# A change to a kernel

A Trainium2 kernel in raw Bass for eight cores. Each change is traced through the code before it is run; then its result is given, and at the end why.

## The inputs

From the reference program:

~~~python
kernel_name = 'mk_sandwich_d1_jaxref_2048_fb4429'
def setup_inputs(seed: int = 0):
    np.random.seed(seed)
    _w = jnp.asarray
    def _L0_attn_setup():
        import jax, jax.numpy as jnp
        import numpy as np
        DIM = 2048
        HEADS = 32
        WINDOW = 8
        B = 4
        N = 197
        def _local_mask(w, n):
            i = jnp.arange(n)[:, None]
            j = jnp.arange(n)[None, :]
            d = jnp.abs(i - j).astype(jnp.float32)
            in_win = (j >= i - w) & (j < i + w)
            return jnp.where(in_win, (w - d / 2.0) / w, 0.0)
        key = jax.random.key(seed)
        k1, k2, k3, k4 = jax.random.split(key, 4)
        x = jax.random.normal(k1, (B, N, DIM), dtype=jnp.float32)
        qkv_w = jax.random.normal(k2, (3 * DIM, DIM), dtype=jnp.float32) * 0.02
        proj_w = jax.random.normal(k3, (DIM, DIM), dtype=jnp.float32) * 0.02
        proj_b = jax.random.normal(k4, (DIM,), dtype=jnp.float32) * 0.02
        return {'x': x, 'qkv_w': qkv_w, 'proj_w': proj_w, 'proj_b': proj_b}
    _L0_attn_in = _L0_attn_setup()
    def _L0_ffn_setup():
        import jax, jax.numpy as jnp
        import numpy as np
        D_IN = 2048
        D_OUT = 2048
        EPS = 1e-05
        key = jax.random.key(seed)
        k_x, k_w = jax.random.split(key)
        x = jax.random.normal(k_x, (8, 2048, D_IN), dtype=jnp.float32)
        weight = jax.random.normal(k_w, (D_OUT, D_IN), dtype=jnp.float32)
        gamma = jnp.ones((D_OUT,), dtype=jnp.float32)
        beta = jnp.zeros((D_OUT,), dtype=jnp.float32)
        ln_weight = jnp.ones((D_IN,), dtype=jnp.float32)
        ln_bias = jnp.zeros((D_IN,), dtype=jnp.float32)
        return {'x': x, 'weight': weight, 'gamma': gamma, 'beta': beta, 'ln_weight': ln_weight, 'ln_bias': ln_bias}
    _L0_ffn_in = _L0_ffn_setup()
    _d = {
        "L0_attn_x": _L0_attn_in["x"],
        "L0_attn_qkv_w": _L0_attn_in["qkv_w"],
        "L0_attn_proj_w": _L0_attn_in["proj_w"],
        "L0_attn_proj_b": _L0_attn_in["proj_b"],
        "L0_ffn_weight": _L0_ffn_in["weight"],
        "L0_ffn_gamma": _L0_ffn_in["gamma"],
        "L0_ffn_beta": _L0_ffn_in["beta"],
        "L0_ffn_ln_weight": _L0_ffn_in["ln_weight"],
        "L0_ffn_ln_bias": _L0_ffn_in["ln_bias"],
    }
    _x0 = _d["L0_attn_x"]
    _d["L0_attn_x"] = jax.random.normal(jax.random.fold_in(jax.random.key(seed), 1), (1, 8192, 2048), dtype=_x0.dtype)
    del _x0
    return _d
~~~

## The kernel

This version passes the check below. Parts that the changes do not touch are left out, as marked.

~~~python
import numpy as np
import ml_dtypes
import concourse.bass as bass
import concourse.mybir as mybir
from concourse.bass_utils import run_bass_kernel_spmd
F32 = mybir.dt.float32
BF16 = mybir.dt.bfloat16
FP8 = mybir.dt.float8e4
U8 = mybir.dt.uint8
AF = mybir.ActivationFunctionType
ALU = mybir.AluOpType
AX = mybir.AxisListType
D = 2048
HD = 64
NCORES = 8
OWN = 1024
HALO = 8
NT = 8
TOK = OWN + 2 * HALO
KWIN = 144
KG = 347
WRAP = 32
BAND = WRAP + 16
SW = NT * BAND
PAIRS = 32
NEG = -1.0e30
EPS = 1e-5
SEQ = 8192
NB = 512
HALFW = 8 * NB
FULLW = 16 * NB
VROW = 8 * 128
V_ITEMS = ([(0, vt) for vt in range(8)] + [(0, 8)] + [(1, vt) for vt in range(8)]
           + [(2, vt) for vt in range(8)] + [(2, 8)] + [(3, vt) for vt in range(8)])
STEPS = 64
ACT_APPLIES = (0, 5, 7)
LEAD = 1
FFN0 = 1 + NT - LEAD
SLOTS = FFN0 + NT
NBANK = 8
HS = 1024
ATT_STRIPS = 27
class Count:
    def __init__(self, nc, name):
        self.sem = nc.alloc_semaphore(name)
        self.n = 0
    def on(self, inst):
        self.n += 1
        inst.then_inc(self.sem, 1)
        return self.n
def build_program():
    nc = bass.Bass("TRN2", target_bir_lowering=False)
    x_hbm = nc.dram_tensor("x_shard", [OWN + 2 * HALO, D], F32, kind="ExternalInput").ap()
    qk_strips = nc.dram_tensor("qk_strips", [32, 128, 16, 128], F32, kind="ExternalInput").ap()
    v_w = nc.dram_tensor("v_w", [4, 4, 128, 4 * NB], F32, kind="ExternalInput").ap()
    proj_wt = nc.dram_tensor("proj_wt", [4, 4, 128, 4 * NB], F32, kind="ExternalInput").ap()
    ffn_wt = nc.dram_tensor("ffn_wt", [D, D], F32, kind="ExternalInput").ap()
    bias_bc = nc.dram_tensor("bias_bc", [3, 128, D], F32, kind="ExternalInput").ap()
    lnwb_bc = nc.dram_tensor("lnwb_bc", [2, 128, D], BF16, kind="ExternalInput").ap()
    masks = nc.dram_tensor("masks", [128, SW], BF16, kind="ExternalInput").ap()
    wrap_in = nc.dram_tensor("wrap_bias", [128, NT * WRAP], BF16, kind="ExternalInput").ap()
    ident_in = nc.dram_tensor("ident", [128, 128], BF16, kind="ExternalInput").ap()
    y_hbm = nc.dram_tensor("y_scratch", [OWN, D], F32, kind="Internal").ap()
    sc_scr = nc.dram_tensor("sc_scr", [1], F32, kind="Internal").ap()
    out_hbm = nc.dram_tensor("out", [OWN, D], F32, kind="ExternalOutput").ap()
    def sem(name):
        return nc.alloc_semaphore(name)
    base = (nc.sbuf_base + 63) // 64 * 64
    at_small = base
# ... lines 70 to 76 left out
    nc.alloc_sbuf_tensor("arena", [128, at_f + size_f - nc.sbuf_base], U8)
    def place(name, cols, dtype, at, rows=128):
        return nc.alloc_sbuf_tensor_at(name, [rows, cols], dtype, offset=at)
    ident = place("identb", 128, BF16, at_small)
# ... lines 81 to 84 left out
    soft = place("soft", 48, F32, at_small + 2176)
    scalev = place("scalev", 1, F32, at_small + 2368)
    colmax = place("colmax", 1, F32, at_small + 2400)
    srow = place("srow", 1, F32, at_small + 2432, rows=1)
    epsv = place("epsv", 1, F32, at_small + 2464)
    eps2 = place("eps2", 1, F32, at_small + 2496)
    attnT = place("attnT", 16 * OWN, BF16, at_attn)
    vwbf = place("vwbf", 2 * FULLW, BF16, at_attn)
    projb = place("projb", D, F32, at_lnp)
    warm = place("warm", 1, F32, at_small + 2592)
    fin = place("fin", 16, F32, at_small + 2528)
    Wp = place("Wp", 4 * FULLW, BF16, at_wp)
    xbuf = place("xbuf", 3 * D, F32, at_wp)
    xbuf3 = place("xbuf3", D, F32, at_f)
    xbuf4 = place("xbuf4", D, F32, at_f + 40960)
    xhalo = place("xhalo", D, F32, at_f + 51840, rows=2 * HALO)
    lnbf = place("lnbf", 2 * D, BF16, at_wp + 24576)
    lnT = place("lnT", 16 * TOK, BF16, at_lnT)
    VTOK = place("VTOK", 16 * VROW, BF16, at_v)
    Wf = place("Wf", 16 * VROW * 2, FP8, at_v)
    fwstage = place("fwstage", 2 * HS, F32, at_f)
    wbf = place("wbf", 4 * D, BF16, at_f + 8192)
    VB = place("VB", 3 * NT * 128, BF16, at_f + 24576)
    wstrip = place("wstrip", 3 * 8 * WRAP, F32, at_f + 30720)
    pn = place("pn", 2 * 8 * WRAP, BF16, at_f + 33792)
    VH = place("VH", D, BF16, at_f + 36352, rows=2 * HALO)
# ... lines 111 to 113 left out
    QT = place("QT", 2 * OWN, BF16, at_f + 51840)
# ... lines 115 to 120 left out
    junk = place("junk", D, BF16, at_f + 65536)
# ... lines 122 to 125 left out
    gam = place("gam", D, F32, at_wp)
    bet = place("bet", D, F32, at_wp + 8192)
# ... lines 128 to 130 left out
    xnT4 = attnT[:].rearrange("p (m c s) -> p m s c", c=128, s=4)
# ... lines 132 to 135 left out
    banks = [nc.alloc_psum_tensor(f"bank{i}", [128, NB], F32) for i in range(8)]
# ... lines 137 to 161 left out
    def xs(u):
        slot = (u - 1) % 5
        if u == 0:
            return xhalo[:]
        return xbuf[:, slot * D:(slot + 1) * D] if slot < 3 else (xbuf3 if slot == 3 else xbuf4)[:]
    def x_rows(u):
        return 2 * HALO if u == 0 else 128
    def x_applied(u):
        count = len([i for i in range(u + 1) if (i in ACT_APPLIES) == (u in ACT_APPLIES)])
        return (applied_s if u in ACT_APPLIES else applied_v), count
    def ls(u):
        return lnbf[:, u % 2 * D:(u % 2 + 1) * D]
    def mvc(u, i, n=1):
        return mv[:, 4 * u + i:4 * u + i + n]
    def x_evac(u, half):
        src = tpx[half].rearrange("p (k c) -> p k c", c=128)
        parts = [(0, 0, 8), (8, 8 + OWN, 8)] if u == 0 else [(0, 8 + 128 * (u - 1), 128)]
        return [(lnT3[:, half * 8:(half + 1) * 8, do:do + wd], src[:, :, so:so + wd]) for so, do, wd in parts]
    def v_evac(n):
        ng, vt = V_ITEMS[n]
        return (VTOK4[:, 4 * ng:4 * ng + 4, vt, :], vbanks[n % 4][:].rearrange("p (h c) -> p h c", c=128))
    def v_by_dve(n):
        return V_ITEMS[n][1] == 8 or n % 2 == 0
    def v_evacuated(n):
        count = len([i for i in range(n + 1) if v_by_dve(i) == v_by_dve(n)])
        return (v_evv if v_by_dve(n) else v_evs), count
# ... lines 188 to 199 left out
    centred = sem("centred")
# ... lines 201 to 209 left out
    def step(g):
        return 0 <= g < STEPS
    def wslot(n):
        return wbf[:, (n % 4) * D:(n % 4 + 1) * D]
    def qt(ph):
        return QT[:, (ph % 2) * OWN:(ph % 2 + 1) * OWN]
    def ktz(ph):
        return KTz[:, (ph % 2) * 2 * TOK:(ph % 2 + 1) * 2 * TOK].rearrange("p (h c) -> p h c", c=TOK)
    def ts4(H):
        return (tstrip[:, (H % 3) * 8 * BAND:(H % 3 + 1) * 8 * BAND]
                .rearrange("p (i h c) -> p i h c", h=2, c=BAND))
    def ws(H):
        return wstrip[:, (H % 3) * 8 * WRAP:(H % 3 + 1) * 8 * WRAP]
    def ws3(H):
        return ws(H).rearrange("p (u c) -> p u c", c=WRAP)
    def ws4(H):
        return ws(H).rearrange("p (i h c) -> p i h c", h=2, c=WRAP)
    def pns(H):
        return pn[:, (H % 2) * 8 * WRAP:(H % 2 + 1) * 8 * WRAP]
    def dm(H):
        return Dm[:, (H % 2) * 32 * WRAP:(H % 2 + 1) * 32 * WRAP]
    def four(ap, H, n):
        b = 4 * (H % 2)
        return ap[:, b * n:(b + 4) * n].rearrange("p (i c) -> p i c", c=n)[:, :, None, :].broadcast_to([128, 4, 2, n])
    def neg_max(H):
        return soft[:, (H % 2) * 24:(H % 2) * 24 + 8]
    def total(H):
        return soft[:, (H % 2) * 24 + 8:(H % 2) * 24 + 16]
    def rtotal(H):
        return soft[:, (H % 2) * 24 + 16:(H % 2) * 24 + 24]
    def each(ap):
        return ap[:, :, None].broadcast_to([128, 8, WRAP])
    def done_groups(G, half):
        return [n for n in range(5 * STEPS // 4) if step(G) and (16 * n + 15) // 10 == 2 * G + half]
    def o_out(H):
        return (attnT4[:, 4 * (H % 2):4 * (H % 2) + 4, H // 2, :],
                obanks[H % 2][:].rearrange("p (i c) -> p i c", c=128))
    def fw_strip(i):
        return ffn_wt[(i // 2) * 128:(i // 2 + 1) * 128, (i % 2) * HS:(i % 2 + 1) * HS]
    def fw_slot(i):
        return fwstage[:, (i % 2) * HS:(i % 2 + 1) * HS]
    def fw_sign(i):
        return Wf[:, (i // 2) * 2 * VROW + (i % 2) * HS:(i // 2) * 2 * VROW + (i % 2 + 1) * HS]
    lead = [("p", t_, ng) for t_, ng in ((0, 0), (0, 1), (1, 0), (1, 1), (2, 0), (2, 1), (0, 2), (1, 2), (2, 2), (0, 3))]
    rest = [("p", t_, ng) for t_ in range(LEAD, NT) for ng in range(4) if ("p", t_, ng) not in lead]
    ffn = [("f", t_, ng) for t_ in range(NT) for ng in range(4)]
    order = lead + rest + ffn
    gidx = {g: i for i, g in enumerate(order)}
# ... lines 258 to 262 left out
    bank_mm = sem("t_bank_mm")
    evacd = sem("t_evacd")
# ... lines 265 to 283 left out
    y_in = [sem("t_y_in0"), sem("t_y_in1")]
    f_made = sem("t_f_made")
    last_made = sem("t_last_made")
    last_sq = sem("t_last_sq")
    last_y = sem("t_last_y")
    last_mean = sem("t_last_mean")
    last_centred = sem("t_last_centred")
    last_out = sem("t_last_out")
    f_sq = sem("t_f_sq")
    f_bias = sem("t_f_bias")
    f_normed = sem("t_f_normed")
    out_made = sem("t_out_made")
    gam_scaled = sem("t_gam_scaled")
    out_done = [sem(f"t_out_done{i}") for i in range(3)]
    v_own = Count(nc, "v_own")
    g_own = Count(nc, "g_own")
    s_own = Count(nc, "s_own")
    def sc(t_, i, n=1):
        return tst[:, t_ * 16 + i:t_ * 16 + i + n]
    def at(t_):
        return abuf[:, (t_ % 3) * D:(t_ % 3 + 1) * D]
    def xb(t_):
        return xnb[:, (t_ % 2) * D:(t_ % 2 + 1) * D]
    def xt(t_):
        return xnblk[:, (t_ % 2) * D:(t_ % 2 + 1) * D]
    def word_blocks(j, a, b):
        return (attnT4[32 * b:32 * b + 32, j].rearrange("p k c -> p (k c)")
                .rearrange("p (m c) -> p m c", c=512)[:, :, 128 * a:128 * a + 128],
                xt(j)[32 * a:32 * a + 32, 512 * b:512 * b + 512].rearrange("p (m c) -> p m c", c=128))
    def ft(t_):
        return fbuf[:, (t_ % 3) * D:(t_ % 3 + 1) * D]
    def yt(t_):
        return ybuf[:, (t_ % 2) * D:(t_ % 2 + 1) * D]
    def bank(i):
        return mbanks[i % NBANK][:]
    def block(ap, ng):
        return ap[:, ng * NB:(ng + 1) * NB]
    def tail_strips(s):
        return range(31, 32) if s == 1 else range(0)
    lead_strips = {6: (27, 28), 8: (29, 30)}
    def job(j):
        return 0 <= j < NT
    with nc.Block() as blk:
        @blk.sync
        def _(q):
# ... lines 329 to 336 left out
            def load_f(i):
                if i >= 2:
                    q.wait_ge(signed, i - 1)
                    q.wait_ge(amaxed, i - 1)
                q.dma_start(out=fw_slot(i), in_=fw_strip(i)).then_inc(fw_in[i % 2], 16)
            def shift_v(ph):
                if ph >= 3:
                    q.wait_ge(o_mm, 2 * (ph - 2))
                done, to = vb_in[ph % 3], VB4[:, ph % 3]
                for a in range(4):
                    q.dma_start(out=to[32 * a + 16:32 * a + 32], in_=VTOK4[32 * a + 16:32 * a + 32, ph]).then_inc(done, 16)
                for a in range(3):
                    q.dma_start(out=to[32 * a:32 * a + 16], in_=VTOK4[32 * a + 32:32 * a + 48, ph]).then_inc(done, 16)
                q.dma_start(out=to[96:112, 0:7, :], in_=VTOK4[0:16, ph, 1:8, :]).then_inc(done, 16)
                q.dma_start(out=to[96:112, 7, :], in_=VH3[:, ph, :]).then_inc(done, 16)
            load_f(0)
# ... lines 353 to 364 left out
            def turn(j):
                q.wait_ge(xn_blk, j + 1)
                for a in range(2):
                    for b in range(4):
                        to, of = word_blocks(j, a, b)
                        q.dma_start(out=to, in_=of).then_inc(xn_low[j], 16)
            def load_y(t_):
                q.wait_ge(y_out, 16 * (t_ + 1))
                if t_ >= 2:
                    q.wait_ge(out_made, t_ - 1)
                q.dma_start(out=yt(t_), in_=y_hbm[128 * t_:128 * t_ + 128, :]).then_inc(y_in[t_ % 2], 16)
# ... lines 376 to 401 left out
            def load_x(u):
                if u >= 6:
                    g_.wait_ge(*x_applied(u - 5))
                g_.dma_start(out=xs(u), in_=x_hbm[HALO + 128 * (u - 1):HALO + 128 * u, :]).then_inc(x_in[u], 16)
            def load_quarter(i):
                c0 = i * 4 * NB
                g_.dma_start(out=vwbf[:, c0:c0 + 4 * NB], in_=v_w[0, i]).then_inc(vq_in[i], 16)
            def load_v(ng):
                g_.dma_start(out=vwbf[:, (ng % 2) * FULLW:(ng % 2 + 1) * FULLW].rearrange("p (q c) -> p q c", q=4),
                             in_=v_w[ng].rearrange("q p c -> p q c")).then_inc(vw_in[ng - 1], 16)
            def load_strip(n):
                if n >= 4:
                    g_.wait_ge(group_mm, 5 * (n // 2 - 1))
                g_.dma_start(out=wslot(n), in_=qk_strips[n // 2 + 16 * (n % 2)].rearrange("p k c -> p (k c)")
                             ).then_inc(qk_in[n % 4], 16)
            def load_proj(ng):
                g_.dma_start(out=Wp[:, ng * FULLW:(ng + 1) * FULLW].rearrange("p (q c) -> p q c", q=4),
                             in_=proj_wt[ng].rearrange("q p c -> p q c")).then_inc(wp_in[ng], 16)
            def wrap(H):
                g_.wait_ge(masked, H + 1)
                first = g_own.on(g_.tensor_add(ws4(H), ts4(H)[:, :, :, 0:WRAP], four(wrapb, H, WRAP)))
                g_.wait_ge(g_own.sem, first)
                g_.tensor_add(ws4(H)[:, :, :, 0:16], ws4(H)[:, :, :, 0:16], ts4(H)[:, :, :, WRAP:BAND]).then_inc(wrapped, 1)
# ... lines 425 to 449 left out
            def centre(H):
                g_.wait_ge(maxed, H + 1)
                g_.tensor_add(ws3(H), ws3(H), each(neg_max(H))).then_inc(centred, 1)
            def norm(H):
                g_.wait_ge(recip, H + 1)
                if H >= 2:
                    g_.wait_ge(turned, H - 1)
                g_.tensor_mul(pns(H).rearrange("p (u c) -> p u c", c=WRAP), ws3(H), each(rtotal(H))).then_inc(normed, 1)
# ... lines 458 to 480 left out
            def xn_high_blocks(c):
                g_.wait_ge(xn_blk, c + 1)
                for a in range(2, 4):
                    for b in range(4):
                        to, of = word_blocks(c, a, b)
                        g_.dma_start(out=to, in_=of).then_inc(xn_high[c], 16)
            def store_y(j):
                g_.dma_start(out=y_hbm[128 * j:128 * j + 128, :], in_=at(j)).then_inc(y_out, 16)
# ... lines 489 to 512 left out
        def _(t):
            def x_transposes(u):
                t.wait_ge(*x_applied(u))
                rows = x_rows(u)
                for half in range(2):
                    if u:
                        t.wait_ge(tx_v if half == 0 else tx_s, u)
                    for k8 in range(8):
                        kc = half * 8 + k8
                        last = t.transpose(tpx[half][:, k8 * 128:k8 * 128 + rows],
                                           ls(u)[0:rows, kc * 128:(kc + 1) * 128], ident[0:rows, 0:rows])
                    last.then_inc(half_tx, 1)
            def v_bank_free(n):
                if n >= 4:
                    t.wait_ge(*v_evacuated(n - 4))
            def v_part(n, i):
                v_tile(n, 4 * i, 4 * i + 4)
# ... lines 530 to 581 left out
            def scores(H):
# ... lines 583 to 589 left out
                for i in range(4):
                    for a in range(4):
                        c0 = 128 * (b0 + i) + 32 * a
                        last = t.matmul(sbanks[H % 2][32 * a:32 * a + 32, 2 * BAND * i:2 * BAND * (i + 1)],
                                        qt(ph)[:, c0:c0 + 32], ktz(ph)[:, :, c0:c0 + BAND], start=True, stop=True)
                last.then_inc(score_mm, 1)
            def values(H):
                ph = H // 2
# ... lines 598 to 604 left out
                for i in range(4):
                    b = 4 * (H % 2) + i
                    for half, rows in ((0, VTOK4[:, ph, b, :]), (1, VB4[:, ph % 3, b, :])):
                        for h in range(2):
                            last = t.matmul(out[64 * h:64 * h + 64, i, :, 16 * half:16 * half + 16],
                                            rows[:, 64 * h:64 * h + 64],
                                            probs[:, :, 2 * i + h, 16 * half:16 * half + 16], start=True, stop=True)
                last.then_inc(o_mm, 1)
            def tail_mm(i, k0, k1):
                stage, t_, ng = order[i]
                for kc in range(k0, k1):
                    if i < 5 and kc in (0, 14, 15):
                        t.wait_ge(o_ev, 2 * max(kc + 1, 14))
                    if kc == 0:
                        if stage == "p" and t_ < 3:
                            t.wait_ge(wp_in[ng], 16)
                        if i >= NBANK:
                            t.wait_ge(evacd, i - NBANK + 1)
                        elif i == 1 or i == 3:
                            t.wait_ge(k_ev, 45 + k_through[i + 1])
                        elif i == 2:
                            t.wait_ge(q_ev, 32)
                        elif i == 7:
                            t.wait_ge(o_ev, PAIRS)
                        elif i == 4 or i == 5:
                            t.wait_ge(masked, PAIRS + i - 5)
                        elif i == 6:
                            t.wait_ge(o_ev, PAIRS - 1)
                    rhs = (Wp[:, (ng * 16 + kc) * NB:(ng * 16 + kc + 1) * NB] if stage == "p"
                           else Wf[:, kc * 2 * VROW + ng * NB:kc * 2 * VROW + (ng + 1) * NB])
                    lhs = attnT4[:, t_, kc, :] if stage == "p" else xnT4[:, 4 * t_ + kc // 4, kc % 4, :]
                    last = t.matmul(bank(i), lhs, rhs,
                                    start=(kc == 0), stop=(kc == 15))
                if k1 == 16:
                    last.then_inc(bank_mm, 1)
            t.wait_ge(ident_in_sem, 16)
            x_transposes(0)
            x_transposes(1)
            x_transposes(2)
            v_part(0, 0)
            x_transposes(3)
            v_part(1, 0)
            v_part(0, 1)
            v_part(1, 1)
            v_part(2, 0)
# ... lines 650 to 696 left out
            def fill(n0, n1):
                for i, kc in early[n0:n1]:
                    tail_mm(i, kc, kc + 1)
# ... lines 700 to 712 left out
                tail_mm(i, 0, 16)
            for s_ in range(1, SLOTS):
                stage, t_ = ("p", s_ - 1 + LEAD) if s_ < FFN0 else ("f", s_ - FFN0)
                if s_ == FFN0:
                    t.wait_ge(signed, 32)
                if stage == "f":
                    t.wait_ge(xn_low[t_], 128)
                    t.wait_ge(xn_high[t_], 128)
                for ng in range(4):
                    if gidx[(stage, t_, ng)] >= len(lead):
                        tail_mm(gidx[(stage, t_, ng)], 0, 16)
        @blk.scalar
        def _(s):
            def x_copy(u):
                s.wait_ge(half_tx, 2 * u + 2)
                for dst, src in x_evac(u, 1):
                    last = s.copy(dst, src)
                last.then_inc(tx_s, 1)
            def v_copy(n):
                s.wait_ge(tile_mm, n + 1)
                if V_ITEMS[n][1] == 8:
                    if n > 8:
                        s.wait_ge(*v_evacuated(8))
                    for i in range(2):
                        s.copy(vhal[32 * i:32 * i + 2 * HALO, :],
                               vbanks[n % 4][64 + 32 * i:64 + 32 * i + 2 * HALO, :]).then_inc(v_half, 1)
                    return
                dst, src = v_evac(n)
                s.copy(dst, src).then_inc(v_evs, 1)
            def qk_copy(gg):
                ph, gi = divmod(gg, 5)
                is_k, c0, wd = groups[gi]
                s.wait_ge(group_mm, gg + 1)
                if ph >= 2:
                    s.wait_ge(score_mm, 2 * (ph - 1))
                if is_k:
                    s.copy(ktz(ph)[0:64, 0, c0:c0 + wd], qkbanks[gg % 3][0:64, 0:wd])
                    s.copy(ktz(ph)[64:128, 1, c0:c0 + wd], qkbanks[gg % 3][64:128, 0:wd]).then_inc(k_ev, 1)
                else:
                    s.copy(qt(ph)[:, c0 - 8:c0 - 8 + wd], qkbanks[gg % 3][:, 0:wd]).then_inc(q_ev, 1)
            def sign(i):
                if i < ATT_STRIPS:
                    s.wait_ge(o_mm, 2 * (i // 2 + 1))
                s.wait_ge(fw_in[i % 2], 16 * (i // 2 + 1))
                s.activation(fw_sign(i), fw_slot(i), AF.Sign, saturate=False).then_inc(signed, 1)
            def rstd(dst, src, n, ready, eps, scale=1.0):
                s.wait_ge(ready, n)
                s.wait_ge(s_own.sem, s_own.on(s.activation(dst, src, AF.Ln, bias=eps[:], scale=scale)))
                return s.activation(dst, dst, AF.Exp, scale=-0.5)
            def x_rstd(u):
                rstd(mvc(u, 2), mvc(u, 1), u + 1, var_ready, epsv).then_inc(rstd_ready, 1)
            def x_apply(u):
                rows = x_rows(u)
                s.wait_ge(var_ready, u + 1)
                s.wait_ge(s_own.sem, s_own.on(s.activation(mvc(u, 2)[0:rows], mvc(u, 1)[0:rows], AF.Ln,
                                                          bias=epsv[0:rows, :])))
                s.wait_ge(s_own.sem, s_own.on(s.activation(mvc(u, 2)[0:rows], mvc(u, 2)[0:rows], AF.Exp, scale=-0.5)))
                s.wait_ge(s_own.sem, s_own.on(s.activation(mvc(u, 3)[0:rows], mvc(u, 0)[0:rows], AF.Identity,
                                                          scale=mvc(u, 2)[0:rows])))
                if u >= 2:
                    s.wait_ge(half_tx, 2 * (u - 2) + 2)
                s.activation(ls(u)[0:rows, :], xs(u), AF.Identity, scale=mvc(u, 2)[0:rows],
                             bias=mvc(u, 3)[0:rows]).then_inc(applied_s, 1)
            s.wait_ge(consts, 3)
            s.activation(warm[:], warm[:], AF.Exp)
# ... lines 778 to 803 left out
            def expo(H):
                s.wait_ge(centred, H + 1)
                s.activation(ws(H), ws(H), AF.Exp).then_inc(exped, 1)
            def o_copy(H):
                s.wait_ge(o_mm, H + 1)
                dst, src = o_out(H)
                s.copy(dst, src).then_inc(o_ev, 1)
# ... lines 811 to 831 left out
            for n, strips in lead_strips.items():
                s.wait_ge(evacd, n + 1)
                for i in strips:
                    sign(i)
            for s_ in range(1, SLOTS + 1):
                todo = list(tail_strips(s_))
                j, u = s_ - 1, s_ - FFN0 - 1
                if job(j):
                    s.wait_ge(evacd, gidx[("p", j, 3)] + 1)
                    if j:
                        s.wait_ge(y_sq, j)
                    s.activation(junk[:], at(j), AF.Square, accum_out=sc(j, 4)).then_inc(a_sq, 1)
                if s_ == FFN0:
                    s.wait_ge(max_in, 16)
                    s.wait_ge(gb_in[0], 16)
                    s.activation(gam[:], gam[:], AF.Identity, scale=scalev[:]).then_inc(gam_scaled, 1)
                if 0 <= u < NT - 1:
                    s.wait_ge(f_made, u + 1)
# ... lines 850 to 853 left out
                    else:
                        s.wait_ge(f_sq, u)
                    s.activation(junk[:], ft(u), AF.Square, accum_out=sc(u, 14)).then_inc(f_sq, 1)
                if job(j):
                    rstd(sc(j, 7), sc(j, 6), j + 1, a_var, epsv).then_inc(a_rstd, 1)
                for i in todo:
                    sign(i)
                if 0 <= u < NT - 1:
                    rstd(sc(u, 14), sc(u, 14), u + 1, f_var, epsv).then_inc(f_rstd, 1)
                    s.wait_ge(f_bias, u + 1)
                    s.activation(ft(u), ft(u), AF.Identity, bias=sc(u, 15), scale=sc(u, 14)).then_inc(f_normed, 1)
                if u == NT - 2:
                    s.wait_ge(f_sq, NT - 1)
                    for ng in range(4):
                        if ng == 3:
                            s.wait_ge(y_in[(NT - 1) % 2], 16 * ((NT - 1) // 2 + 1))
                            s.activation(yt(NT - 1), yt(NT - 1), AF.Identity, bias=sc(NT - 1, 8), scale=-1.0
                                         ).then_inc(last_y, 1)
                        s.wait_ge(last_made, ng + 1)
                        s.activation(block(junk, ng), block(ft(NT - 1), ng), AF.Square,
                                     accum_out=fin[:, 4 + ng:5 + ng]).then_inc(last_sq, 1)
                if u == NT - 1:
                    s.wait_ge(last_sq, 4)
                    s.wait_ge(f_var, NT)
                    s.wait_ge(s_own.sem, s_own.on(s.activation(fin[:, 11:12], fin[:, 7:8], AF.Ln, bias=fin[:, 12:13],
                                                              scale=1.0 / D)))
                    s.activation(fin[:, 11:12], fin[:, 11:12], AF.Exp, scale=-0.5).then_inc(f_rstd, 1)
                    s.wait_ge(last_mean, 1)
                    for ng in (2, 3):
                        s.activation(block(ft(u), ng), block(ft(u), ng), AF.Identity,
                                     bias=fin[:, 13:14]).then_inc(last_centred, 1)
                if job(j):
                    s.wait_ge(y_made, j + 1)
                    s.wait_ge(a_sq, j + 1)
                    if job(u):
                        s.wait_ge(f_sq, u + 1)
                    s.activation(junk[:], at(j), AF.Square, accum_out=sc(j, 10)).then_inc(y_sq, 1)
                    rstd(sc(j, 12), sc(j, 12), j + 1, y_var, eps2, 1.0 + EPS).then_inc(y_rstd, 1)
        @blk.vector
        def _(v):
            def then(inst):
                v.wait_ge(v_own.sem, v_own.on(inst))
            def x_stats(u):
                rows = x_rows(u)
                v.wait_ge(x_in[u], 32 if u == 0 else 16)
                for c in range(4):
                    done = v_own.on(v.bn_stats(bnst[0:rows, 24 * u + 6 * c:24 * u + 6 * c + 6],
                                               xs(u)[:, c * NB:(c + 1) * NB]))
                v.wait_ge(v_own.sem, done)
                if u not in ACT_APPLIES:
                    v.bn_aggr(mvc(u, 0, 2)[0:rows], bnst[0:rows, 24 * u:24 * u + 24]).then_inc(var_ready, 1)
                    return
                then(v.bn_aggr(mvc(u, 0, 2)[0:rows], bnst[0:rows, 24 * u:24 * u + 24]))
                v.tensor_scalar(mvc(u, 0)[0:rows], mvc(u, 0)[0:rows], -1.0, None, ALU.mult).then_inc(var_ready, 1)
            def x_apply(u):
                if u >= 2:
                    v.wait_ge(half_tx, 2 * (u - 2) + 2)
                v.wait_ge(rstd_ready, len([i for i in range(u + 1) if i not in ACT_APPLIES]))
                v.tensor_scalar(ls(u), xs(u), mvc(u, 0), mvc(u, 2), ALU.subtract, ALU.mult).then_inc(applied_v, 1)
            def x_copy(u):
                v.wait_ge(half_tx, 2 * u + 1)
                for dst, src in x_evac(u, 0):
                    last = v.tensor_copy(dst, src)
                last.then_inc(tx_v, 1)
            def v_copy(n):
                ng, vt = V_ITEMS[n]
                v.wait_ge(tile_mm, n + 1)
                if vt == 8:
                    for i in range(2):
                        v.wait_ge(v_half, 2 * (n // 16) + i + 1)
                        rows = slice(32 * i, 32 * i + 2 * HALO)
                        last = v.tensor_add(VH[:, (ng + i) * NB:(ng + i + 1) * NB], vbanks[n % 4][rows, :], vhal[rows, :])
                    last.then_inc(v_evv, 1)
                    return
                dst, src = v_evac(n)
                v.tensor_copy(dst, src).then_inc(v_evv, 1)
            def mask(H):
                if H >= 3:
                    v.wait_ge(wrapped, H - 2)
                v.wait_ge(score_mm, H + 1)
                v.tensor_mul(ts4(H), sbanks[H % 2][:, 0:8 * BAND].rearrange("p (i h c) -> p i h c", h=2, c=BAND),
                             four(maskm, H, BAND)).then_inc(masked, 1)
            def amax(i):
                v.wait_ge(fw_in[i % 2], 16 * (i // 2 + 1))
                v.reduce_max(amaxc[:, i:i + 1], fw_slot(i), axis=AX.X,
                             apply_absolute_value=True).then_inc(amaxed, 1)
# ... lines 940 to 976 left out
            def top(H):
                v.wait_ge(wrapped, H + 1)
                v.reduce_max(neg_max(H), ws3(H), axis=AX.X, negate=True).then_inc(maxed, 1)
            def sums(H):
                v.wait_ge(exped, H + 1)
                then(v.reduce_sum(total(H), ws3(H), axis=AX.X))
                v.reciprocal(rtotal(H), total(H)).then_inc(recip, 1)
            def turn(H):
                v.wait_ge(normed, H + 1)
                if H >= 2:
                    v.wait_ge(o_mm, H - 1)
                for a in range(4):
                    rows = slice(32 * a, 32 * a + 32)
                    last = v.transpose(dm(H)[rows, 256 * a:256 * a + 256], pns(H)[rows, :])
                last.then_inc(turned, 1)
# ... lines 992 to 1012 left out
            def evac(t_, ng):
                i = gidx[("p", t_, ng)]
                v.wait_ge(bank_mm, i + 1)
                v.scalar_tensor_tensor(at(t_)[:, ng * NB:(ng + 1) * NB], bank(i), 1.0,
                                       projb[:, ng * NB:(ng + 1) * NB], ALU.mult, ALU.add,
                                       accum_out=sc(t_, ng)).then_inc(evacd, 1)
            def evac_ffn(t_, ng):
                i = gidx[("f", t_, ng)]
                if ng == 0 and t_ >= 3:
                    v.wait_ge(out_done[t_ % 3], 16 * (t_ // 3))
                v.wait_ge(bank_mm, i + 1)
                v.tensor_mul(ft(t_)[:, ng * NB:(ng + 1) * NB], bank(i),
                             gam[:, ng * NB:(ng + 1) * NB]).then_inc(evacd, 1)
            def stats_of(total_, squares, mean, var, sq_sem, n, var_sem):
                then(v.tensor_scalar(mean, total_, 1.0 / D, None, ALU.mult))
                then(v.tensor_mul(total_, mean, mean))
                v.wait_ge(sq_sem, n)
                v.tensor_scalar(var, squares, 1.0 / D, total_, ALU.mult, ALU.subtract).then_inc(var_sem, 1)
            v.wait_ge(projb_in, 16)
            for n, (stage, t_, ng) in enumerate(lead):
# ... lines 1033 to 1036 left out
            v.wait_ge(lnp_in[1], 16)
            for s_ in range(1, SLOTS + 1):
                j, c, u, p = s_ - 1, s_ - 2, s_ - FFN0, s_ - FFN0 - 1
                def take(ng):
                    if s_ < FFN0:
                        if ng == 0 and s_ >= 3:
                            v.wait_ge(y_out, 16 * (s_ - 2))
                        if ("p", s_, ng) not in lead:
                            evac(s_, ng)
                    elif s_ < SLOTS:
                        evac_ffn(u, ng)
                    if u == NT - 1:
                        v.wait_ge(evacd, gidx[("f", u, ng)] + 1)
                        v.scalar_tensor_tensor(block(ft(u), ng), block(ft(u), ng), 1.0, block(bet, ng), ALU.mult, ALU.add,
                                               accum_out=fin[:, ng:ng + 1]).then_inc(last_made, 1)
                if s_ == 2:
                    v.wait_ge(amaxed, 32)
                    v.reduce_max(colmax[:], amaxc[:, 0:32], axis=AX.X).then_inc(col_max, 1)
                if job(c):
                    v.wait_ge(y_sq, c + 1)
                    then(v.scalar_tensor_tensor(ymid[:], at(c), sc(c, 11), lnw[:], ALU.subtract, ALU.mult))
                    v.wait_ge(y_rstd, c + 1)
                    v.scalar_tensor_tensor(xb(c), ymid[:], sc(c, 12), lnb[:], ALU.mult, ALU.add).then_inc(xn_made, 1)
                    if c == 0:
                        v.wait_ge(signed, 32)
# ... lines 1062 to 1068 left out
                if s_ == FFN0:
                    v.wait_ge(gam_scaled, 1)
                    v.wait_ge(gb_in[1], 16)
                if job(j):
                    v.wait_ge(evacd, gidx[("p", j, 3)] + 1)
                    then(v.reduce_sum(sc(j, 9), sc(j, 0, 4), axis=AX.X))
                    stats_of(sc(j, 9), sc(j, 4), sc(j, 5), sc(j, 6), a_sq, j + 1, a_var)
                take(0)
                if p == NT - 1:
                    v.wait_ge(last_made, 4)
                    summed = v_own.on(v.reduce_sum(fin[:, 8:9], fin[:, 0:4], axis=AX.X))
                    v.wait_ge(last_sq, 3)
                    part = v_own.on(v.reduce_sum(fin[:, 14:15], fin[:, 4:7], axis=AX.X))
                    v.wait_ge(v_own.sem, summed)
                    square = v_own.on(v.tensor_mul(fin[:, 9:10], fin[:, 8:9], fin[:, 8:9]))
                    v.wait_ge(v_own.sem, part)
                    v.wait_ge(v_own.sem, square)
                    then(v.tensor_scalar(fin[:, 10:11], fin[:, 14:15], 1.0 / D, EPS, ALU.mult, ALU.add))
                    v.scalar_tensor_tensor(fin[:, 12:13], fin[:, 9:10], -1.0 / (D * D), fin[:, 10:11],
                                           ALU.mult, ALU.add).then_inc(f_var, 1)
                    v.tensor_scalar(fin[:, 13:14], fin[:, 8:9], -1.0 / D, None, ALU.mult).then_inc(last_mean, 1)
                    v.wait_ge(last_mean, 1)
                    v.wait_ge(last_sq, 4)
                    for ng in (0, 1):
                        centred = v_own.on(v.tensor_scalar(block(ft(p), ng), block(ft(p), ng), fin[:, 13:14], None, ALU.add))
                    v.wait_ge(v_own.sem, centred)
                    v.wait_ge(f_rstd, NT)
                    v.wait_ge(last_y, 1)
                    for ng in range(4):
                        if ng >= 2:
                            v.wait_ge(last_centred, ng - 1)
                        v.scalar_tensor_tensor(block(ft(p), ng), block(ft(p), ng), fin[:, 11:12], block(yt(p), ng),
                                               ALU.mult, ALU.subtract).then_inc(out_made, 1)
                    continue
                if job(p):
                    v.wait_ge(f_made, p + 1)
                    stats_of(sc(p, 13), sc(p, 14), sc(p, 15), sc(p, 14), f_sq, p + 1, f_var)
                if job(j):
                    v.wait_ge(a_rstd, j + 1)
                    v.tensor_mul(sc(j, 8), sc(j, 5), sc(j, 7))
                    v.wait_ge(xre_in, 16 * (j + 1))
                    v.wait_ge(a_sq, j + 1)
                    v.scalar_tensor_tensor(at(j), at(j), sc(j, 7), xre[:], ALU.mult, ALU.add,
                                           accum_out=sc(j, 9)).then_inc(y_made, 1)
                for i in tail_strips(s_):
                    amax(i)
                take(1)
                if job(p):
                    v.wait_ge(f_rstd, p + 1)
                    then(v.tensor_mul(sc(p, 15), sc(p, 15), sc(p, 14)))
                    v.tensor_scalar(sc(p, 15), sc(p, 15), sc(p, 8), -1.0, ALU.add, ALU.mult).then_inc(f_bias, 1)
                take(2)
                if job(j):
                    if s_ < FFN0 - 1:
                        take(3)
                    v.wait_ge(y_made, j + 1)
                    stats_of(sc(j, 9), sc(j, 10), sc(j, 11), sc(j, 12), y_sq, j + 1, y_var)
                def residual():
                    v.wait_ge(y_in[p % 2], 16 * (p // 2 + 1))
                    v.wait_ge(f_normed, p + 1)
                    v.tensor_add(ft(p), ft(p), yt(p)).then_inc(out_made, 1)
                if job(p) and u == NT - 1:
                    residual()
                if not (job(j) and s_ < FFN0 - 1):
                    take(3)
                if 0 <= u < NT - 1:
                    v.wait_ge(evacd, gidx[("f", u, 3)] + 1)
                    v.scalar_tensor_tensor(ft(u), ft(u), 1.0, bet[:], ALU.mult, ALU.add,
                                           accum_out=sc(u, 13)).then_inc(f_made, 1)
                if job(p) and u < NT - 1:
                    residual()
    return nc
_NC_CACHE = {}
def column_blocks(w):
    return np.ascontiguousarray(w.T.reshape(4, 4, 128, 4, NB).transpose(3, 0, 2, 1, 4).reshape(4, 4, 128, 4 * NB))
def _host_prep(L0_attn_x, L0_attn_qkv_w, L0_attn_proj_w, L0_attn_proj_b,
               L0_ffn_weight, L0_ffn_gamma, L0_ffn_beta, L0_ffn_ln_weight,
               L0_ffn_ln_bias):
    bf = ml_dtypes.bfloat16
# ... lines 1148 to 1198 left out
def kernel(**inputs):
    in_maps = _host_prep(**inputs)
    if "nc" not in _NC_CACHE:
        _NC_CACHE["nc"] = build_program()
    nc = _NC_CACHE["nc"]
    res = run_bass_kernel_spmd(nc, in_maps, core_ids=list(range(NCORES)))
    out = np.concatenate([np.asarray(res.results[c]["out"]) for c in range(NCORES)], axis=0)
    return out.reshape(1, SEQ, D).astype(np.float32)
~~~

## The check

Each version is built for the chip and then run in the instruction-level simulator with its race detector on. The run must end, and the outputs must be finite and agree with the reference within bounds. A version can fail by a data race, a semaphore race, a deadlock, NaN or inf, wrong values, a read of memory that it has not written, or a refusal by the build. The simulator fills memory that was never written with NaN and refuses most reads of bytes that still belong to an earlier tile.

## Change 1, to the kernel above

~~~diff
--- before.py
+++ after.py
@@ -39,6 +39,7 @@
 SLOTS = FFN0 + NT
 NBANK = 8
 HS = 1024
+HALFB = NB // 2
 ATT_STRIPS = 27
 class Count:
     def __init__(self, nc, name):
@@ -91,8 +92,8 @@
     attnT = place("attnT", 16 * OWN, BF16, at_attn)
     vwbf = place("vwbf", 2 * FULLW, BF16, at_attn)
     projb = place("projb", D, F32, at_lnp)
-    warm = place("warm", 1, F32, at_small + 2592)
-    fin = place("fin", 16, F32, at_small + 2528)
+    warm = place("warm", 1, F32, at_small + 2608)
+    fin = place("fin", 20, F32, at_small + 2528)
     Wp = place("Wp", 4 * FULLW, BF16, at_wp)
     xbuf = place("xbuf", 3 * D, F32, at_wp)
     xbuf3 = place("xbuf3", D, F32, at_f)
@@ -294,6 +295,7 @@
     f_normed = sem("t_f_normed")
     out_made = sem("t_out_made")
     gam_scaled = sem("t_gam_scaled")
+    last_half = sem("t_last_bank_half_mm")
     out_done = [sem(f"t_out_done{i}") for i in range(3)]
     v_own = Count(nc, "v_own")
     g_own = Count(nc, "g_own")
@@ -637,6 +639,15 @@
                                     start=(kc == 0), stop=(kc == 15))
                 if k1 == 16:
                     last.then_inc(bank_mm, 1)
+            def last_group():
+                i, t_ = len(order) - 1, NT - 1
+                t.wait_ge(evacd, i - NBANK + 1)
+                for half, done in ((0, last_half), (1, bank_mm)):
+                    for kc in range(16):
+                        c0 = kc * 2 * VROW + 3 * NB + HALFB * half
+                        last = t.matmul(bank(i)[:, HALFB * half:HALFB * (half + 1)], xnT4[:, 4 * t_ + kc // 4, kc % 4, :],
+                                        Wf[:, c0:c0 + HALFB], start=(kc == 0), stop=(kc == 15))
+                    last.then_inc(done, 1)
             t.wait_ge(ident_in_sem, 16)
             x_transposes(0)
             x_transposes(1)
@@ -719,7 +730,9 @@
                     t.wait_ge(xn_low[t_], 128)
                     t.wait_ge(xn_high[t_], 128)
                 for ng in range(4):
-                    if gidx[(stage, t_, ng)] >= len(lead):
+                    if s_ == SLOTS - 1 and ng == 3:
+                        last_group()
+                    elif gidx[(stage, t_, ng)] >= len(lead):
                         tail_mm(gidx[(stage, t_, ng)], 0, 16)
         @blk.scalar
         def _(s):
@@ -869,17 +882,23 @@
                             s.wait_ge(y_in[(NT - 1) % 2], 16 * ((NT - 1) // 2 + 1))
                             s.activation(yt(NT - 1), yt(NT - 1), AF.Identity, bias=sc(NT - 1, 8), scale=-1.0
                                          ).then_inc(last_y, 1)
-                        s.wait_ge(last_made, ng + 1)
-                        s.activation(block(junk, ng), block(ft(NT - 1), ng), AF.Square,
-                                     accum_out=fin[:, 4 + ng:5 + ng]).then_inc(last_sq, 1)
+                        if ng < 3:
+                            s.wait_ge(last_made, ng + 1)
+                            s.activation(block(junk, ng), block(ft(NT - 1), ng), AF.Square,
+                                         accum_out=fin[:, ng:ng + 1]).then_inc(last_sq, 1)
+                    for half, to in ((0, 3), (1, 7)):
+                        cols = slice(3 * NB + HALFB * half, 3 * NB + HALFB * (half + 1))
+                        s.wait_ge(last_made, 4 + half)
+                        s.activation(junk[:, cols], ft(NT - 1)[:, cols], AF.Square,
+                                     accum_out=fin[:, to:to + 1]).then_inc(last_sq, 1)
                 if u == NT - 1:
-                    s.wait_ge(last_sq, 4)
+                    s.wait_ge(last_sq, 5)
                     s.wait_ge(f_var, NT)
                     s.wait_ge(s_own.sem, s_own.on(s.activation(fin[:, 11:12], fin[:, 7:8], AF.Ln, bias=fin[:, 12:13],
                                                               scale=1.0 / D)))
                     s.activation(fin[:, 11:12], fin[:, 11:12], AF.Exp, scale=-0.5).then_inc(f_rstd, 1)
                     s.wait_ge(last_mean, 1)
-                    for ng in (2, 3):
+                    for ng in (1, 2, 3):
                         s.activation(block(ft(u), ng), block(ft(u), ng), AF.Identity,
                                      bias=fin[:, 13:14]).then_inc(last_centred, 1)
                 if job(j):
@@ -1043,12 +1062,20 @@
                             v.wait_ge(y_out, 16 * (s_ - 2))
                         if ("p", s_, ng) not in lead:
                             evac(s_, ng)
-                    elif s_ < SLOTS:
+                    elif s_ < SLOTS and not (u == NT - 1 and ng == 3):
                         evac_ffn(u, ng)
-                    if u == NT - 1:
+                    if u == NT - 1 and ng < 3:
                         v.wait_ge(evacd, gidx[("f", u, ng)] + 1)
                         v.scalar_tensor_tensor(block(ft(u), ng), block(ft(u), ng), 1.0, block(bet, ng), ALU.mult, ALU.add,
-                                               accum_out=fin[:, ng:ng + 1]).then_inc(last_made, 1)
+                                               accum_out=fin[:, 15 + ng:16 + ng]).then_inc(last_made, 1)
+                    elif u == NT - 1:
+                        for half, (done, n) in enumerate(((last_half, 1), (bank_mm, len(order)))):
+                            c0 = HALFB * half
+                            cols = slice(3 * NB + c0, 3 * NB + c0 + HALFB)
+                            v.wait_ge(done, n)
+                            then(v.tensor_mul(ft(u)[:, cols], bank(len(order) - 1)[:, c0:c0 + HALFB], gam[:, cols]))
+                            v.scalar_tensor_tensor(ft(u)[:, cols], ft(u)[:, cols], 1.0, bet[:, cols], ALU.mult, ALU.add,
+                                                   accum_out=fin[:, 18 + half:19 + half]).then_inc(last_made, 1)
                 if s_ == 2:
                     v.wait_ge(amaxed, 32)
                     v.reduce_max(colmax[:], amaxc[:, 0:32], axis=AX.X).then_inc(col_max, 1)
@@ -1075,10 +1102,10 @@
                     stats_of(sc(j, 9), sc(j, 4), sc(j, 5), sc(j, 6), a_sq, j + 1, a_var)
                 take(0)
                 if p == NT - 1:
-                    v.wait_ge(last_made, 4)
-                    summed = v_own.on(v.reduce_sum(fin[:, 8:9], fin[:, 0:4], axis=AX.X))
-                    v.wait_ge(last_sq, 3)
-                    part = v_own.on(v.reduce_sum(fin[:, 14:15], fin[:, 4:7], axis=AX.X))
+                    v.wait_ge(last_made, 5)
+                    summed = v_own.on(v.reduce_sum(fin[:, 8:9], fin[:, 15:20], axis=AX.X))
+                    v.wait_ge(last_sq, 4)
+                    part = v_own.on(v.reduce_sum(fin[:, 14:15], fin[:, 0:4], axis=AX.X))
                     v.wait_ge(v_own.sem, summed)
                     square = v_own.on(v.tensor_mul(fin[:, 9:10], fin[:, 8:9], fin[:, 8:9]))
                     v.wait_ge(v_own.sem, part)
@@ -1088,15 +1115,13 @@
                                            ALU.mult, ALU.add).then_inc(f_var, 1)
                     v.tensor_scalar(fin[:, 13:14], fin[:, 8:9], -1.0 / D, None, ALU.mult).then_inc(last_mean, 1)
                     v.wait_ge(last_mean, 1)
-                    v.wait_ge(last_sq, 4)
-                    for ng in (0, 1):
-                        centred = v_own.on(v.tensor_scalar(block(ft(p), ng), block(ft(p), ng), fin[:, 13:14], None, ALU.add))
-                    v.wait_ge(v_own.sem, centred)
+                    v.wait_ge(last_sq, 5)
+                    then(v.tensor_scalar(block(ft(p), 0), block(ft(p), 0), fin[:, 13:14], None, ALU.add))
                     v.wait_ge(f_rstd, NT)
                     v.wait_ge(last_y, 1)
                     for ng in range(4):
-                        if ng >= 2:
-                            v.wait_ge(last_centred, ng - 1)
+                        if ng:
+                            v.wait_ge(last_centred, ng)
                         v.scalar_tensor_tensor(block(ft(p), ng), block(ft(p), ng), fin[:, 11:12], block(yt(p), ng),
                                                ALU.mult, ALU.subtract).then_inc(out_made, 1)
                     continue
@@ -1112,22 +1137,28 @@
                                            accum_out=sc(j, 9)).then_inc(y_made, 1)
                 for i in tail_strips(s_):
                     amax(i)
-                take(1)
-                if job(p):
+                def bias():
                     v.wait_ge(f_rstd, p + 1)
                     then(v.tensor_mul(sc(p, 15), sc(p, 15), sc(p, 14)))
                     v.tensor_scalar(sc(p, 15), sc(p, 15), sc(p, 8), -1.0, ALU.add, ALU.mult).then_inc(f_bias, 1)
+                def residual():
+                    v.wait_ge(y_in[p % 2], 16 * (p // 2 + 1))
+                    v.wait_ge(f_normed, p + 1)
+                    v.tensor_add(ft(p), ft(p), yt(p)).then_inc(out_made, 1)
+                if u == NT - 1:
+                    bias()
+                take(1)
+                if u == NT - 1:
+                    residual()
+                if job(p) and u < NT - 1:
+                    bias()
                 take(2)
                 if job(j):
                     if s_ < FFN0 - 1:
                         take(3)
                     v.wait_ge(y_made, j + 1)
                     stats_of(sc(j, 9), sc(j, 10), sc(j, 11), sc(j, 12), y_sq, j + 1, y_var)
-                def residual():
-                    v.wait_ge(y_in[p % 2], 16 * (p // 2 + 1))
-                    v.wait_ge(f_normed, p + 1)
-                    v.tensor_add(ft(p), ft(p), yt(p)).then_inc(out_made, 1)
-                if job(p) and u == NT - 1:
+                if job(p) and NT - 3 <= u < NT - 1:
                     residual()
                 if not (job(j) and s_ < FFN0 - 1):
                     take(3)
@@ -1135,7 +1166,7 @@
                     v.wait_ge(evacd, gidx[("f", u, 3)] + 1)
                     v.scalar_tensor_tensor(ft(u), ft(u), 1.0, bet[:], ALU.mult, ALU.add,
                                            accum_out=sc(u, 13)).then_inc(f_made, 1)
-                if job(p) and u < NT - 1:
+                if job(p) and u < NT - 3:
                     residual()
     return nc
 _NC_CACHE = {}
~~~

### Trace

1. The diff, in order.
- Adds `HALFB = 256`.
- `fin` grows from 16 to 20 F32 columns, and `warm` moves from byte 2592 to 2608.
- New semaphore `last_half`.
- TensorE: new `last_group` replaces `tail_mm` for the last group. It touches `bank(63)`, `xnT4`, `Wf`, `evacd`, `last_half` and `bank_mm`.
- TensorE loop: the branch at `s_ == SLOTS - 1 and ng == 3`.
- ScalarE: squares go to fin 0, 1, 2, 3 and 7; `last_sq` reaches 5; centring covers blocks 1, 2 and 3.
- VectorE `take`: sums go to fin 15 to 19; the last block is evacuated in two halves without `evacd`.
- VectorE final stage: new counts, ranges and centring split.
- VectorE: `bias` becomes a helper, and it and the existing helper `residual` are called at different points.

2. Placement. `fin` starts at 2528 and takes 20*4 = 80 bytes, so it ends at 2608, exactly where `warm` begins; `eps2` ends at 2500. `warm` now ends at 2612 instead of 2596. The size of the small region is in left-out lines 70 to 76, so the next region's start is not shown. Between the two tensors themselves nothing overlaps.

3. Which group is last? FFN0 = 1+8-1 = 8 and SLOTS = 16, so the TensorE loop ends at s_ = 15 with stage "f", t_ = 7. `order` holds 32 + 32 = 64 groups; index 63 is ("f",7,3), and `bank(63)` is bank 7. `last_group` waits `evacd` for 63-8+1 = 56, which covers group 55, the earlier holder of bank 7. `bank_mm` is raised once by the second half and reaches 64 = `len(order)`. The `rhs` column is kc*2*VROW + 1536 + 256*half, which matches `tail_mm` with ng = 3. Operands and counts agree.

4. Do the two accumulation groups in one bank destroy each other? Half 0 runs all 16 matmuls, kc = 0..15, before half 1 issues `start=True`. By the Trainium skill's PSUM page, a first matmul clears the written bits of the whole 2 KiB bank but not the data, and half 0 needs no further accumulation. The columns 0..255 and 256..511 are disjoint, so the values in half 0 survive.

5. Who reads bank 7, and when? VectorE in `take(3)` at s_ = 15 runs `v.wait_ge(done, n)` with (last_half, 1), then `v.tensor_mul(ft(u)[:, cols], bank(len(order) - 1)[:, c0:c0 + HALFB], ...)` with c0 = 0. It reads bank 7, columns 0..255, on all 128 partitions.
On TensorE the loop `for half, done in ((0, last_half), (1, bank_mm))` attaches `last_half` to the 16th matmul and continues with kc = 0 of half 1. That writes bank 7, columns 256..511, on all 128 partitions. No wait stands between the halves; the only one is `evacd` at the start.

6. Does any line separate that read from those writes? TensorE waits for nothing that VectorE raises after half 0. VectorE waits for `bank_mm` 64 only before the second `tensor_mul`. So the half 0 read and the 16 half 1 matmuls are unordered.
The bytes are disjoint, but the bank and all four quadrants are the same. The PSUM page states that a TensorE write and a VectorE read of one bank and quadrant at once raise `PSUM_COLLISION`, with disjoint columns included, and that hardware does not stall them.
Timing makes overlap the expected case. Sixteen 256-column matmuls take at least about 16*107 ns = 1.7 µs. If VectorE is already waiting at `last_half`, its read of 256 columns starts right after half 0 and falls within that window. The work before it (`bias`, `take(1)`, `residual`, `take(2)`) could delay it, but no semaphore forces it past the matmuls. This is a bank conflict that nothing orders.

7. Does the rest of the code show same-bank sharing to be harmless? In the V halo item, ScalarE copies partitions 64+32i while VectorE adds from partitions 32i of the same bank: different quadrants, which the page permits. From i = NBANK on, `tail_mm` reuses a bank only after `evacd`. Neither place resembles step 6.

8. `last_made` and `last_sq`. ng = 0, 1, 2 give `last_made` 1..3, and the halves give 4 and 5. ScalarE waits 1, 2, 3, 4, 5 in that order and raises `last_sq` to 5. VectorE sums fin[15:20] after `last_made` 5, five written columns. `part` sums fin[0:4] after `last_sq` 4, which are the squares of blocks 0..2 and half 0. The final Ln takes fin[7] as input, scaled by 1/D, after `last_sq` 5; that is half 1. Columns 4..6 are not read. The variance is complete.

9. Centring. ScalarE raises `last_centred` three times, for blocks 1, 2 and 3; VectorE waits for ng = 1, 2, 3 and centres block 0 itself under `then`. VectorE's block 0 write follows `last_sq` 5, after ScalarE's reads of it. These orders hold.

10. Does dropping `evacd` 64 leave a waiter? The printed waits go up to 56 on TensorE and to `gidx[("f", u, ng)] + 1` with ng < 3 for u = 7, that is 63, raised by `evac_ffn`. No printed wait needs 64. Left-out lines cannot be judged.

11. Moved `residual` and `bias`. For s_ = 9..12 (u = 1..4), `residual` runs at the end; for u = 5, 6, before `take(3)`; for u = 7, after `take(1)`. So p = 0..6 each run once, in order. At u = 7, `bias` waits `f_rstd` 7: `stats_of` for p = 6 has already been issued, and ScalarE handles its u = 6 at s_ = 15 before the `u == NT - 2` block. `residual` needs `f_normed` 7, raised there before any `last_made` wait. `load_y(7)` needs `out_made` 6, raised at s_ = 14. No cycle appears, and the VectorE wait before `take(2)` is met without it.

12. Weighing. Counts, columns, values and wait cycles all close on the printed lines. What stays open is the region bound in step 2, with no evidence of trouble, and the unordered access in steps 5 and 6: VectorE reads half 0 of bank 7 while TensorE may write half 1 of the same bank and quadrants. The forecast is that the check reports this PSUM bank conflict as a race in the last group; a pass would require the detector to compare bytes only.

Verdict before the run: it fails with a data race (chance of passing: 20 in 100).

### Result

The version was refused by the build.

~~~text
AssertionError: SBUF tensor warm_57 offset=19120 not aligned to 32
  line 1233, in kernel: _NC_CACHE["nc"] = build_program()
  line 95, in build_program: warm = place("warm", 1, F32, at_small + 2608)
  line 80, in place: return nc.alloc_sbuf_tensor_at(name, [rows, cols], dtype, offset=at)
~~~

## Trying a fix

The message names `warm` at offset 19120 and a required multiple of 32. The call is `place("warm", 1, F32, at_small + 2608)`, so `at_small` is 16512, or 516*32; 2608 is 81*32 + 16, and the change from 2592 set the refusal off. `fin` at 2528, or 79*32, remains aligned. A repair needs an aligned offset. The next one, 2624, may enter the following region, whose start is left out. At 2592 `warm` shares only `fin[:, 16:17]`. Its printed use follows `consts` early on ScalarE. VectorE first writes that column in `take(1)` of the last tile, after `bias()` waits for `f_rstd` 7, raised by later ScalarE work. The lifetimes are therefore ordered, and all 20 columns of `fin` can stay.

~~~diff
--- before.py
+++ after.py
@@ -93,5 +93,5 @@
     vwbf = place("vwbf", 2 * FULLW, BF16, at_attn)
     projb = place("projb", D, F32, at_lnp)
-    warm = place("warm", 1, F32, at_small + 2608)
+    warm = place("warm", 1, F32, at_small + 2592)
     fin = place("fin", 20, F32, at_small + 2528)
     Wp = place("Wp", 4 * FULLW, BF16, at_wp)
~~~

Offset 16512 + 2592 = 19104 is 597*32, so placement should be accepted without enlarging the small region. The shared word is safe if the left-out uses of `warm` are also early. The refusal came before any instruction ran, so the unordered halves of bank 7 in step 6 remain untested. Their bytes are disjoint, but a detector that guards whole banks may report them; that is the larger risk. Chance of passing: 63 in 100.

The patched version failed with a data race.

~~~text
PsumBankConflict: PSUM bank conflict (core 0): DVE READ(bank6) and the earlier PE WRITE(bank6) both use PSUM bank 6, partitions 0-31, and nothing orders them: the earlier instruction is PE instruction #4064 and engine DVE is only synchronized with PE instructions through #4048. Two engines may not access one 2048-byte PSUM bank within the same 32-partition quadrant at the same time, reads included and whether or not their bytes overlap (here partitions 0-127 on PE and 0-127 on DVE): the bank is one single-ported RAM per partition and the hardware does not arbitrate. On trn2 the NEFF runs to completion and NRT reports TRAINIUM_NC_ERROR_TYPE_PSUM_COLLISION (NRT_EXEC_COMPLETED_WITH_ERR, code 1004), a colliding read can return corrupted data and a colliding Activation or DVE write is mostly dropped; measured for every pairing of a PE write, an Activation read or write and a DVE read or write in one block, clean across quadrants and across banks. Order the two with a semaphore wait, or put them on different banks. (neuron-cc's scheduler fences such pairs, in a pass concourse does not run;
~~~

### A second try, on top of the first

The run shows that the placement fault is gone and that the fault of steps 5 and 6, which it hid, now appears. The message names a DVE read and a PE write of `bank6`, on partitions 0-127 of both. DVE is synchronized through PE #4048, while the write is #4064: those 16 instructions match the 16 matmuls of half 1, which run after `last_half` without a wait for VectorE. `bank6` is likely what `mbanks`, set in left-out lines, gives for `bank(63)`. A repair can either order that read and half 1 with a wait, whichever comes first, or use two banks. Two banks keep the intended independence of the halves. `bank(64)` selects the entry of `bank(56)`, last held by ("f", 6, 0), whose evacuation raises `evacd` to 57. No later group claims it, so half 1 must wait for 57.

~~~diff
--- before.py
+++ after.py
@@ -642,9 +642,9 @@
             def last_group():
                 i, t_ = len(order) - 1, NT - 1
-                t.wait_ge(evacd, i - NBANK + 1)
                 for half, done in ((0, last_half), (1, bank_mm)):
+                    t.wait_ge(evacd, i + half - NBANK + 1)
                     for kc in range(16):
                         c0 = kc * 2 * VROW + 3 * NB + HALFB * half
-                        last = t.matmul(bank(i)[:, HALFB * half:HALFB * (half + 1)], xnT4[:, 4 * t_ + kc // 4, kc % 4, :],
+                        last = t.matmul(bank(i + half)[:, HALFB * half:HALFB * (half + 1)], xnT4[:, 4 * t_ + kc // 4, kc % 4, :],
                                         Wf[:, c0:c0 + HALFB], start=(kc == 0), stop=(kc == 15))
                     last.then_inc(done, 1)
@@ -1074,5 +1074,5 @@
                             cols = slice(3 * NB + c0, 3 * NB + c0 + HALFB)
                             v.wait_ge(done, n)
-                            then(v.tensor_mul(ft(u)[:, cols], bank(len(order) - 1)[:, c0:c0 + HALFB], gam[:, cols]))
+                            then(v.tensor_mul(ft(u)[:, cols], bank(len(order) - 1 + half)[:, c0:c0 + HALFB], gam[:, cols]))
                             v.scalar_tensor_tensor(ft(u)[:, cols], ft(u)[:, cols], 1.0, bet[:, cols], ALU.mult, ALU.add,
                                                    accum_out=fin[:, 18 + half:19 + half]).then_inc(last_made, 1)
~~~

Half 0 uses `bank(63)` and half 1 `bank(64)`, so the unordered read and writes no longer share a bank. `evacd` 57 comes from the first block of tile 6, before VectorE needs either half, so the wait forms no cycle. Reader and writer use matching columns. The remaining risk is a later fault in the final statistics, or a late use of `warm` in a left-out line; the printed counts close. Chance of passing: 85 in 100.

The patched version passed the check.

The run confirms both repairs together: `warm` at an aligned offset, and the halves in separate banks behind their own `evacd` waits, which cures both faults; the patched version was not run on a chip. All of the split stays. What it gives up is a word of its own for `warm`, which now shares `fin[:, 16:17]`. That 2624 might enter the next region, and which entry of `mbanks` is `bank6`, were guesses at left-out lines.

## Why change 1 failed

The builder's rule, stated by its message, decides the first result: an SBUF offset passed to `nc.alloc_sbuf_tensor_at`, called as `place` calls it, must be a multiple of 32. The old constant 2592 = 81*32 met it. The new one arose when `fin` grew to 80 bytes and its end, 2528 + 80 = 2608, was taken without rounding up. The assertion stops `build_program` before any engine block is reached.

The second fault has its own rule, on the Trainium skill's PSUM page: a TensorE write and a VectorE read may not meet in one bank and quadrant, even on disjoint columns. Before the change `tail_mm` wrote the whole bank and raised `bank_mm` only after its last matmul, so every write to it came before the read. Raising `last_half` midway removed that protection.

On a chip. The build refuses this version, so no program exists and nothing reaches a chip.

The trace in hindsight. Step 2 went wrong. It tested only overlap, as if any free byte were a legal start. The printed offsets beside it pointed the other way: 2176, 2368, 2400, 2432, 2464, 2496, 2528 and 2592 are all multiples of 32, and `base` is rounded to 64.

Steps 5 and 6 found a second, real fault, and the first try's run reported it once the refusal was gone. They call the bank 7, which is the index into `mbanks`; the message's name for it is `bank6`. Step 12 ranked that fault first, although a build refusal comes before any race. It also found "no evidence of trouble" in the placement, which the misaligned offset contradicts, so the verdict named a data race where the build refused the version.

The patched version passes with the counts and ranges of steps 8 and 9, the moved helpers of step 11 and no `evacd` 64, as step 10 allowed.

To carry over. When a change moves or adds a tensor placed at a hand-written SBUF byte offset, check the offset against the builder's 32-byte alignment as well as for overlap with its neighbours. When it lets a reader start on part of a PSUM bank, check that a wait orders it against every access by another engine to the same bank and 32-partition quadrant, whichever columns they touch.
